# A change to a kernel

A Trainium2 kernel in raw Bass. Each change is traced through the code before it is run; then its result is given, and at the end why.

## The inputs

From the reference program:

~~~python
kernel_name = 'mk_early_fusion_d1_tok_img256_r4_eae486'
~~~

The reference program's inputs, by name, type and shape:

~~~text
x: float32 [32, 1, 64, 64]
txt: float32 [32, 128, 64]
L0_tok_weight: float32 [1600, 64]
L0_tok_bias: float32 [64]
L0_attn_Wq: float32 [64, 64]
L0_attn_Wk: float32 [64, 64]
L0_attn_Wv: float32 [64, 64]
L0_ffn_hl_w: float32 [4, 16, 64]
L0_ffn_hl_b: float32 [4, 16]
L0_ffn_wq: float32 [4, 4, 16, 16]
L0_ffn_wk: float32 [4, 16, 16]
L0_ffn_wv: float32 [4, 16, 16]
L0_ffn_gate_w: float32 [4, 4, 64]
L0_ffn_gate_b: float32 [4, 4]
L0_ffn_ln_g: float32 [16]
L0_ffn_ln_b: float32 [16]
L0_ffn_fc1_w: float32 [16, 16]
L0_ffn_fc1_b: float32 [16]
L0_ffn_fc2_w: float32 [16, 16]
L0_ffn_fc2_b: float32 [16]
L0_ffn_fnorm_g: float32 [16]
L0_ffn_fnorm_b: float32 [16]
L0_ffn_fgate_w: float32 [4, 64]
~~~

## The kernel

This version passes the check below. Parts that the changes do not touch are left out, as marked.

~~~python
import numpy as np
from contextlib import ExitStack
import concourse.bass as bass
from concourse import mybir
F32 = mybir.dt.float32
BF16 = mybir.dt.bfloat16
ALU = mybir.AluOpType
ACT = mybir.ActivationFunctionType
AX = mybir.AxisListType.X
B = 32
NTOK = 4
NTXT = 128
S = NTOK + NTXT
D = 64
NH, NE, HD = 4, 4, 16
HP = 32
PH, PW, STEP = 64, 25, 12
PW2 = (PW + 1) // 2
P = 128
MAIN = 128
TAIL = S - MAIN
DUO = 2
# ... lines 23 to 25 left out
NMASK = P + 2 * NE * P + S + DUO * TAIL
TILES = B + 1
ARENA = 14080
BUFS = 3
STACKS = 4
# ... lines 31 to 36 left out
HALF = QCOLS // 2
PCOLS = HALF + S
# ... lines 39 to 45 stand in the diff
CA = {}
C128 = {}
C64 = {}
def _columns(table, *parts):
    at = 0
    for name, n in parts:
        table[name] = (at, at + n)
        at += n
# ... lines 54 to 62 stand in the diff
CB = 8
CHUNKS = B // CB
# ... lines 65 to 82 stand in the diff
    def at(self, g, name):
        return g * len(self.order) + (self.order.index(name) + 1)
# ... lines 85 to 87 left out
V1 = Marks("sum inv gs g2 mix half mixed y")
V5 = Marks("z y2")
# ... lines 90 to 95 left out
    def at(self, name):
        return self.order.index(name) + 1
# ... lines 98 to 101 left out
class Chain:
    def __init__(self, eng, sem, base=0):
        self.eng, self.sem, self.base, self.n = eng, sem, base, 0
    def mark(self, ins):
        ins.then_inc(self.sem, 1)
        self.n += 1
# ... lines 108 to 114 stand in the diff
            return ctx.enter_context(nc.sbuf_tensor(name, shape, dt))
        def sem(name):
            return ctx.enter_context(nc.semaphore(name))
        arena = sb("arena", [P, ARENA])
        class Carve:
            def __init__(self, store, size):
                self.store, self.size, self.at = store, size, 0
            def take(self, rows, *shape):
# ... lines 123 to 128 left out
                    return a
                return a.rearrange("p (%s) -> p %s" % (" ".join(names), " ".join(names)), **dict(zip(names[1:], shape[1:])))
# ... lines 131 to 137 stand in the diff
            return k128[0:rows, a:b]
        def w(name):
            a, b = C64[name]
            return k64[:, a:b]
# ... lines 142 to 144 left out
        ident = ca_("ident")
# ... lines 146 to 229 left out
        sx_t = sb("sx_t", [P, B, TAIL])
        nz_t = sb("nz_t", [P, B, TAIL])
        u_tail = sb("u_tail", [P, NE, B, TAIL])
# ... lines 233 to 239 stand in the diff
        pT = late2.take(P, NH, NE * P)
        u_sb = late2.take(P, QCOLS)
        late = Carve(arena, ARENA)
# ... lines 243 to 256 stand in the diff
                self.lg = then(P, n, NE * NH)
                self.gm = then(P, n, NH)
                self.ginv = then(P, n, NH)
                self.g2 = then(P, n * NE * NH)
                self.om = then(P, n * NE, D)
                self.omh = then(P, n, 2, D)
                self.mixed = then(P, n, D)
                self.y = then(P, n, D)
                self.ysq = then(P, n, D)
                self.yn = then(P, n, D)
# ... lines 267 to 274 stand in the diff
                self.hp = then(P, n * NH, NH)
                self.hg = then(P, n, NH)
                self.hm = then(P, n)
                self.hinv = then(P, n)
        below = Carve(arena, B * D)
# ... lines 280 to 301 stand in the diff
        s_k64 = sem("s_k64")
        s_mk = sem("s_mk")
# ... lines 304 to 307 left out
        s_late = sem("s_late")
# ... lines 309 to 348 left out
        s_w2c = sem("s_w2c")
# ... lines 350 to 357 left out
        s_resid = sem("s_resid")
# ... lines 359 to 384 left out
        s_oc = sem("s_oc")
# ... lines 386 to 389 left out
        s_v1 = sem("s_v1")
# ... lines 391 to 395 left out
        s_fxT = sem("s_fxT")
        s_fc1 = sem("s_fc1")
# ... lines 398 to 403 stand in the diff
        s_csq2 = sem("s_csq2")
        s_cvar2 = sem("s_cvar2")
# ... lines 406 to 409 left out
        s_v8 = sem("s_v8")
        s_c_out = sem("s_c_out")
# ... lines 412 to 426 stand in the diff
            return v.rearrange("p (k j r) -> p k j r", j=DUO, r=DROWS)
        def duo_at(s):
# ... lines 429 to 436 left out
        def _(sp):
            sp.dma_start(xs2[0:PH], x.rearrange("b c r w -> r (b c) w")).then_inc(s_x_in, 16)
            for q in range(CHUNKS):
                rows = slice(q * CB, (q + 1) * CB)
                sp.dma_start(text[:, rows, :], txt[rows, :, :].rearrange("b t d -> t b d")).then_inc(s_txt[q], 16)
            def send_h1(i):
                if i == 0:
                    sp.wait_ge(s_h1, GROUPS)
                cols = slice(i * GB, (i + 1) * GB)
                sp.dma_start(h1c[NTOK:P, cols, :], h1t[0:P - NTOK, cols, :]).then_inc(s_h1_in, 16)
            def send_part(b, part, ready):
                p = b % BUFS
                sp.wait_ge(ready, b + 1)
                for i in range(PAIRS):
                    rows = slice(i * HD, (i + 1) * HD)
                    if Q_PART[i] == part:
                        sp.dma_start(qstack[b % STACKS][rows], parts[p][:, part, 0:HALF]).then_inc(stack_in[b % STACKS], 16)
                    if K_PART[i] == part:
                        sp.dma_start(kstack[b % STACKS][rows], parts[p][0:P:2, part, HALF:PCOLS]).then_inc(stack_in[b % STACKS], 16)
            def send_high(b):
                if b >= STACKS:
                    sp.wait_ge(s_p2, NH * (b - STACKS + 1))
# ... lines 459 to 462 left out
            def send_m(b):
                p = b % BUFS
                sp.wait_ge(s_mev, b + 1)
# ... lines 466 to 473 stand in the diff
                    first = min(first, B - 1)
                    sp.dma_start(out[first:first + n, 0:MAIN, :].rearrange("b t d -> t b d"), res[:, 0:n, :]).then_inc(s_c_out, 16)
            for b in range(BUFS):
                send_high(b)
                send_rest(b)
            def step_b(s):
                if BUFS <= s + 2 < B:
# ... lines 481 to 490 stand in the diff
            for s in range(LAST_STEP + 1):
                step_b(s)
            for part in DRAIN:
                if part is not None and part[1] == 8:
                    send_out(part[0])
            sp.wait_ge(s_c_out, 16 * (CGROUPS + 1))
        @block.gpsimd
        def _(pool):
            pool.dma_start(tokw_sb[:], tokw).then_inc(s_w_in, 16)
# ... lines 500 to 570 left out
            def c_affine(g):
# ... lines 572 to 575 left out
                pool.tensor_tensor(u.fo_g, u.fo, c("fn_g").unsqueeze(1).broadcast_to([P, u.n, D]), ALU.mult).then_inc(s_fo, 1)
                pool.wait_ge(s_fo, 2 * g + 1)
                pool.tensor_tensor(u.fo_b, u.fo_g, c("fn_b").unsqueeze(1).broadcast_to([P, u.n, D]), ALU.add).then_inc(s_fo, 1)
            def send_token(i):
                if i == 0:
                    pool.wait_ge(s_h1, GROUPS)
                    pool.wait_ge(s_kv, KV.at("h1"))
                if i < TAIL:
                    pool.dma_start(h1c[i:P:TAIL, B, :], h1t[P - NTOK + i:P - NTOK + i + 1]).then_inc(s_h1_tok, 16)
                else:
                    n = i - TAIL
                    pool.dma_start(h1c[n:n + 1, 0:B, :], h1k[n:P:NTOK, :]).then_inc(s_h1_tok, 16)
            def own_ends(p):
# ... lines 589 to 591 left out
                pool.tensor_tensor(pt_end[:], pt_row[:, MAIN:S].unsqueeze(1).broadcast_to([P, DUO, TAIL]),
                                   whose.rearrange("p (j t) -> p j t", j=DUO), ALU.mult).then_inc(s_end, 1)
            def step_b(s):
                if duo_at(s) is not None:
# ... lines 596 to 603 stand in the diff
                if BUFS <= s + 2 < B:
                    low(s + 2)
                g = c_at(s, 2)
# ... lines 607 to 634 left out
        def _(act):
# ... lines 636 to 649 left out
            def exps(g):
                for odd in range(2):
# ... lines 652 to 655 left out
                    for k in range(PAIRS_G):
                        act.activation(probs[g % 2][:, 2 * k + odd, :], banks[2 * (g % 2) + odd][:, k * S:(k + 1) * S], ACT.Exp,
                                       bias=nmax[g % 2][:, 2 * odd + k:2 * odd + k + 1]).then_inc(s_e, 1)
# ... lines 659 to 677 left out
            def sx_out(g):
                act.wait_ge(s_hl, g + 1)
                act.activation(sx_of(g * GB, GB).rearrange("p (k o t) -> p o k t", o=2, t=S)[:, :, :, NTOK:S],
                               banks[5][:, :].rearrange("p (o k t) -> p o k t", o=2, t=P), ACT.Identity,
                               bias=c("hl_b")).then_inc(s_hlc, 1)
# ... lines 683 to 705 left out
            def tok_sx():
                act.wait_ge(s_kp, KP.at("hl"))
                act.wait_ge(s_cst, 16 * N_CST)
                act.activation(sxT[:].rearrange("p (b t) -> p b t", t=S)[:, :, 0:NTOK],
                               banks[6][:, 0:P].rearrange("p (b n) -> p b n", n=NTOK), ACT.Identity,
                               bias=c("hl_b")).then_inc(s_ka, 1)
            def high(b):
                act.wait_ge(s_proj, b + 1)
                if b >= BUFS:
                    act.wait_ge(stack_in[(b - BUFS) % STACKS], 16 * SENDS * rounds(b - BUFS))
                act.activation(parts[b % BUFS][:, 0, :], proj_bank(b)[:, 0:PCOLS], ACT.Copy).then_inc(s_high, 1)
            def mid(b):
                act.wait_ge(s_rest, b + 1)
                act.activation(parts[b % BUFS][:, 1, :], rest[:], ACT.Copy).then_inc(s_mid, 1)
            act.wait_ge(s_k64, 16)
            act.activation(warm[:, 0:1], w("tok_b"), ACT.Gelu)
            for c_ in range(CHUNKS):
                square1(c_)
# ... lines 724 to 730 stand in the diff
            tok_out()
# ... lines 732 to 738 left out
            for s in range(STEPS):
                if s == 5:
                    act.wait_ge(s_cst, 16 * N_CST)
# ... lines 742 to 771 left out
            def tail_probs(p):
# ... lines 773 to 776 left out
                act.activation(ptT4[:], banks[7][0:DUO * TAIL, S + P:S + 2 * P], ACT.Copy).then_inc(s_ttc, 1)
            def m_out(b):
                act.wait_ge(s_mT, b + 1)
                if b > 0:
                    act.wait_ge(m_in[(b - 1) % STACKS], 16 * rounds(b - 1))
# ... lines 782 to 787 left out
            def values_out(b):
                act.wait_ge(s_val, b + 1)
                if b >= BUFS:
                    act.wait_ge(s_ut, (b - BUFS) // DUO + 1)
                ins = act.activation(va[b % BUFS][:, :, 0:HD], banks[6][:, 0:D].rearrange("t (n d) -> t n d", n=NH), ACT.Copy)
                if b % DUO == 1:
                    ins = act.activation(va_t[b // DUO % 2][:, :, 0:HD],
                                         banks[6][0:DUO * TAIL, D:2 * D].rearrange("t (n d) -> t n d", n=NH), ACT.Copy)
                ins.then_inc(s_vals, 1)
# ... lines 797 to 803 stand in the diff
                u = unit(g)
                act.wait_ge(s_v0, V0.at(g, "sub"))
                act.activation(u.lg, u.lg, ACT.Exp).then_inc(s_gexp, 1)
            def c_square1(g):
                u = unit(g)
                act.wait_ge(s_v1, V1.at(g, "y"))
                if reused(g):
                    act.wait_ge(s_cvar1, g)
                act.activation(u.ysq, u.y, ACT.Square, scale=float(HD) ** -0.5).then_inc(s_csq1, 1)
            def c_fxT(g):
                u = unit(g)
# ... lines 815 to 833 stand in the diff
                act.activation(u.ysq2, b5[:, :, 0:D], ACT.Square, scale=float(HD) ** -0.5).then_inc(s_csq2, 1)
            def c_hexp(g):
                u = unit(g)
                act.wait_ge(s_v7, V7.at(g, "sub"))
                act.activation(u.hg, u.hg, ACT.Exp).then_inc(s_hexp, 1)
            def c_part(s, k, do):
                g = c_at(s, k)
                if g is not None:
                    do(g)
            def step_b(s):
# ... lines 844 to 849 stand in the diff
                    high(s + 2)
                if p is not None:
# ... lines 852 to 862 left out
                    values_out(s)
# ... lines 864 to 875 stand in the diff
                elif k == 1:
                    c_square1(g)
                elif k == 3:
                    c_fxT(g)
# ... lines 880 to 885 stand in the diff
            def split_tails():
# ... lines 887 to 900 left out
        def _(dve):
            dve.memset(gmat2[:], 0.0).then_inc(s_late, 1)
            for p in range(BUFS):
                dve.memset(va[p][:], 1.0).then_inc(s_late, 1)
            for p in range(2):
                dve.memset(va_t[p][:], 1.0).then_inc(s_late, 1)
            for p in range(STACKS):
                dve.memset(kstack[p][ROWS:ROWS + PARTS, :, :], -1.0).then_inc(s_late, 1)
            dve.wait_ge(s_gm, 1)
# ... lines 910 to 919 stand in the diff
                return v.unsqueeze(2).broadcast_to([P, n, D])
            def center1(c_):
# ... lines 922 to 924 left out
                src = text[:, CB * c_:CB * (c_ + 1), :]
                a = ch.mark(dve.tensor_reduce(nsum1[:], src, axis=AX, op=ALU.add, negate=True))
                ch.need(a)
                dve.scalar_tensor_tensor(xn1[c_], spread(nsum1[:], CB), 1.0 / D, src, ALU.mult, ALU.add).then_inc(s_xc1, 1)
# ... lines 929 to 933 left out
            def scale1(c_):
                dve.wait_ge(s_rs1, c_ + 1)
                dve.tensor_tensor(xn1[c_], xn1[c_], spread(rstd1[c_ % 2][:], CB), ALU.mult).then_inc(s_xn1, 1)
            def v_out(c_, bank):
                dve.wait_ge(s_v, c_ + 1)
                dve.tensor_scalar(v_all[:, CB * c_:CB * (c_ + 1), 0:D], bank[:, :].rearrange("p (b d) -> p b d", d=D),
                                  float(D) ** -0.5, None, ALU.mult).then_inc(s_vc, 1)
# ... lines 941 to 956 left out
            def center2(g):
# ... lines 958 to 960 left out
                src = h1t[:, GB * g:GB * (g + 1), :]
# ... lines 962 to 1033 left out
            def take_rest(b):
# ... lines 1035 to 1037 left out
                dve.tensor_tensor(rest[:], proj_bank(b)[:, 0:PCOLS], parts[b % BUFS][:, 0, :], ALU.subtract).then_inc(s_rest, 1)
            def consts():
                dve.wait_ge(s_mk, 16)
                dve.tensor_copy(masks_sb[:], masks_f).then_inc(s_late, 1)
# ... lines 1042 to 1047 stand in the diff
                dve.tensor_copy(sx_rep[:], tails[:, 0:NH, :].unsqueeze(2).broadcast_to([P, NH, B, TAIL])).then_inc(s_rep, 1)
            center1(0)
# ... lines 1050 to 1131 left out
            def mask_tail(p):
# ... lines 1133 to 1135 left out
                two = slice(p * DUO, (p + 1) * DUO)
                dve.tensor_tensor(u_tail[:, :, two, :].rearrange("p e j t -> p j e t"),
                                  banks[7][:, S + 2 * P:S + 2 * P + DUO * DROWS].rearrange("p (j e t) -> p j e t", j=DUO, e=NE),
                                  nz_t[:, two, :].unsqueeze(2).broadcast_to([P, DUO, NE, TAIL]), ALU.mult).then_inc(s_utc, 1)
# ... lines 1140 to 1149 left out
            def c_gates1(g):
                u = unit(g)
# ... lines 1152 to 1158 stand in the diff
                need("rden")
                dve.tensor_tensor(u.pl.rearrange("p a (e n) -> p a e n", e=NE), o[:, :, D + NH:OC].rearrange("p a (e n) -> p a e n", e=NE),
                                  u.rden.unsqueeze(2).broadcast_to([P, u.n * NE, NE, NH]), ALU.mult).then_inc(s_v0, 1)
# ... lines 1162 to 1171 left out
            def c_mix(g):
                u = unit(g)
                def need(name):
                    dve.wait_ge(s_v1, V1.at(g, name))
                l4 = u.lg.rearrange("p t (e n) -> p t e n", e=NE)
                dve.wait_ge(s_gexp, g + 1)
                dve.tensor_reduce(u.gm, by_head(u.lg), axis=AX, op=ALU.add).then_inc(s_v1, 1)
                need("sum")
                dve.reciprocal(u.ginv, u.gm).then_inc(s_v1, 1)
                need("inv")
                dve.tensor_tensor(l4, l4, gates(u, u.ginv), ALU.mult).then_inc(s_v1, 1)
                need("gs")
                dve.tensor_tensor(u.g2, u.lg.rearrange("p t f -> p (t f)"), u.rden.rearrange("p a n -> p (a n)"), ALU.mult).then_inc(s_v1, 1)
                need("g2")
                dve.tensor_tensor(u.om.rearrange("p a (n d) -> p a n d", n=NH),
                                  tiles_of(g).rearrange("p t e f -> p (t e) f")[:, :, 0:D].rearrange("p a (n d) -> p a n d", n=NH),
                                  u.g2.rearrange("p (a n) -> p a n", n=NH).unsqueeze(3).broadcast_to([P, u.n * NE, NH, HD]),
                                  ALU.mult).then_inc(s_v1, 1)
                need("mix")
                o4 = u.om.rearrange("p (t e) d -> p t e d", e=NE)
                dve.tensor_tensor(u.omh, o4[:, :, 0:2], o4[:, :, 2:4], ALU.add).then_inc(s_v1, 1)
                need("half")
                dve.tensor_tensor(u.mixed, u.omh[:, :, 0], u.omh[:, :, 1], ALU.add).then_inc(s_v1, 1)
                need("mixed")
# ... lines 1196 to 1202 stand in the diff
            def spread(u, rs):
                return rs.unsqueeze(2).broadcast_to([P, u.n * NH, HD])
# ... lines 1205 to 1210 left out
            def c_norm1(g):
                u = unit(g)
                dve.wait_ge(s_crs1, 2 * g + 2)
                if reused(g):
                    dve.wait_ge(s_turn1, g)
                dve.tensor_tensor(u.yn.rearrange(heads, n=NH), u.y.rearrange(heads, n=NH), spread(u, u.rs_1), ALU.mult).then_inc(s_cyn1, 1)
# ... lines 1217 to 1232 stand in the diff
                u = unit(g)
                dve.wait_ge(s_csq2, g + 1)
# ... lines 1235 to 1237 left out
            def c_head_gates(g):
# ... lines 1239 to 1246 left out
                dve.tensor_tensor(u.hp.rearrange("p (t n) m -> p t n m", n=NH), u.yh[:, :, D:YC].rearrange("p t (n m) -> p t n m", n=NH),
                                  rs.rearrange("p (t n) m -> p t n m", n=NH), ALU.mult).then_inc(s_v7, 1)
# ... lines 1249 to 1278 left out
            def c_part(s, k, do):
                g = c_at(s, k)
                if g is not None:
                    do(g)
            def step_b(s):
# ... lines 1284 to 1304 left out
                if duo_at(s + 1) is not None:
                    tail_max(duo_at(s + 1))
# ... lines 1307 to 1322 stand in the diff
                    mask_out(B - 1)
                else:
                    drain(*part)
        @block.tensor
# ... lines 1327 to 1334 stand in the diff
            for i in range(PW2):
                mm = pe.matmul(banks[7][0:D, 0:P], tokw_sb[:, i, :], xs2[:, :, 2 * i:2 * i + STEP * (NTOK - 1) + 1:STEP],
# ... lines 1337 to 1344 left out
            def make_z(c_, bank):
                pe.wait_ge(s_txc, c_ + 1)
                pe.matmul(bank[:, :], gmat2[:], xnT[:, 4 * c_:4 * c_ + 4, 0:P], start=True, stop=True).then_inc(s_z, 1)
# ... lines 1348 to 1435 left out
            def tok_turned():
                pe.wait_ge(s_ka, KA.at("gelu"))
                pe.transpose(banks[7][:, P:P + D], tokT[:], ident[0:D, 0:D]).then_inc(s_kp, 1)
            def tok_keys():
                pe.wait_ge(s_kv, KV.at("xn"))
                pe.transpose(banks[7][:, 2 * P:3 * P], k_xn[:].rearrange("p o d -> p (o d)"), ident).then_inc(s_kp, 1)
            def tok_z():
                pe.wait_ge(s_kv, KV.at("xTt"))
                pe.matmul(banks[7][:, 3 * P:3 * P + D], gmat2[:], xnT[:, :, P:S], start=True, stop=True)
                pe.matmul(banks[7][:, 3 * P + D:4 * P], k_xnT[:], w("wv"), start=True, stop=True).then_inc(s_kp, 1)
            def tok_v():
                pe.wait_ge(s_zc, 2)
                for g in range(GROUPS):
                    n = NTOK * GB
# ... lines 1450 to 1456 stand in the diff
            turn_tokens(2, banks[2])
            turn_tokens(3, banks[3])
# ... lines 1459 to 1470 left out
            for s in range(STEPS):
# ... lines 1472 to 1490 left out
                if s == 5:
                    pe.wait_ge(s_kv, KV.at("xn2"))
                    pe.transpose(banks[6][0:D, 0:P], k_xn2[:], ident).then_inc(s_kp, 1)
                if s == 6:
# ... lines 1495 to 1501 stand in the diff
                if s == 10:
# ... lines 1503 to 1518 left out
            def pass1(b, k):
# ... lines 1520 to 1526 left out
                bank = banks[k % 2]
                blocks = range(NH * NE // 2) if k == 0 else range((k - 1) * NE, k * NE)
                first, keys = (0, LH) if k == 0 else (MAIN, MAIN)
# ... lines 1530 to 1539 left out
            def pass2(b, n):
# ... lines 1541 to 1547 left out
                bank = banks[2 + n % 2]
# ... lines 1549 to 1554 left out
            def weigh_b(b):
                pe.wait_ge(s_ex, NH * (b + 1))
                pe.wait_ge(s_vals, b + 1)
                if b > 0:
                    pe.wait_ge(s_oc, b)
                for n in range(NH):
                    mm = pe.matmul(banks[4][HP * n:HP * (n + 1), :], va[b % BUFS][:, n, :], pT[:, n, :], start=True, stop=True)
                mm.then_inc(s_av, 1)
            def turn_out(i):
# ... lines 1564 to 1568 left out
                bank = banks[0] if i == TAIL_TILE else banks[4]
                for e in range(NE):
                    src = u_sb[:, (e // 2) * HALF + e % 2:(e // 2 + 1) * HALF:2] if i != TAIL_TILE else u_tail[:, e].rearrange("p b t -> p (b t)")
                    mm = pe.matmul(bank[:, e * OC:(e + 1) * OC], src, c("wo")[:, e * OC:(e + 1) * OC], start=True, stop=True)
                mm.then_inc(s_tT, 1)
            def tail_scores(b):
# ... lines 1575 to 1583 left out
                for n in range(NH):
                    rows = slice(HP * n, HP * (n + 1))
# ... lines 1586 to 1614 left out
            def c_turn1(g, s):
# ... lines 1616 to 1623 stand in the diff
                pe.wait_ge(s_fxT, g + 1)
# ... lines 1625 to 1642 stand in the diff
                    c_turn1(g, B + 1)
# ... lines 1644 to 1651 stand in the diff
                if g is not None:
                    do(g, s)
            def before(s, k, sem_, n=1):
                g = c_at(s - 1, k)
                if g is not None:
                    pe.wait_ge(sem_, n * (g + 1))
            def step_b(s):
# ... lines 1659 to 1682 left out
                if s < B:
# ... lines 1684 to 1692 stand in the diff
                if 0 <= s - 1 < B - 1:
                    tail_scores(s - 1)
# ... lines 1695 to 1700 stand in the diff
                c_part(s, 5, c_center2)
            pe.wait_ge(s_rest, BUFS)
            pass1(0, 0)
            pe.wait_ge(s_resid, 2)
            pass1(0, 1)
            pass1(0, 2)
            pe.wait_ge(s_hlc, GROUPS)
            project_tails()
            for s in range(LAST_STEP + 1):
# ... lines 1710 to 1716 stand in the diff
def laid_out(i):
    f = np.float32
    h = {n: np.asarray(v) for n, v in i.items()}
    c128 = np.zeros((P, N128), f)
    ca = np.zeros((P, NA), f)
    c64 = np.zeros((D, N64), f)
    def at(name, table=C128, dst=c128):
        a, b = table[name]
        return dst[:, a:b]
    at("ident", CA, ca)[:] = np.eye(P, dtype=f)
    at("same", CA, ca)[:] = np.kron(np.eye(B, dtype=f), np.ones((NTOK, NTOK), f))
    masks = np.zeros((P, NMASK), f)
    tmask = masks[:, P + 2 * NE * P:]
    wq = at("wq").reshape(P, NE // 2, P)
    wq_t = at("wq_t").reshape(P, NE, D)
# ... lines 1732 to 1739 stand in the diff
        at("hl_b")[r, 0] = h["L0_ffn_hl_b"][n]
        at("hl_b")[HP * n + HD, 0] = 1.0
        at("hl_even", CA, ca)[0:D, r] = h["L0_ffn_hl_w"][n].T
        at("hl_odd", CA, ca)[D:P, r] = h["L0_ffn_hl_w"][n].T
        for e in range(NE):
# ... lines 1745 to 1754 left out
            for e2 in range(NE):
                wo[r, e, D + NH + e2 * NH + n] = h["L0_ffn_gate_w"][n, e2, e * HD:(e + 1) * HD]
                wo[HP * n + HD, 0, D + NH + e2 * NH + n] = h["L0_ffn_gate_b"][n, e2]
# ... lines 1758 to 1772 stand in the diff
    at("wv", C64, c64)[:] = h["L0_attn_Wv"].T
# ... lines 1774 to 1783 left out
    rows = masks[:, P:P + NE * P].reshape(P, NE, MAIN)[:, :, LH:]
    cols = masks[:, P + NE * P:P + 2 * NE * P].reshape(P, NE // 2, 2, LH, 2)
    for k in range(P):
        rows[k, :, k // 2 + 1:] = BIG
# ... lines 1788 to 1794 stand in the diff
    nc = bacc.Bacc("TRN2", target_bir_lowering=False, num_devices=1)
# ... lines 1796 to 1803 left out
~~~

## The check

Each version is built for the chip and then run in the instruction-level simulator with its race detector on. The run must end, and the outputs must be finite and agree with the reference within bounds. A version can fail by a data race, a semaphore race, a deadlock, NaN or inf, wrong values, a read of memory that it has not written, or a refusal by the build. The simulator fills memory that was never written with NaN and refuses most reads of bytes that still belong to an earlier tile.

## Change 1, to the kernel above

~~~diff
--- before.py
+++ after.py
@@ -39,7 +39,7 @@
 SENDS = 2 * PAIRS
 LH = MAIN // 2
 P1 = 3
-RING = 9
+RING = 8
 OC = D + NH + NE * NH
 YC = D + NH * NH
 BIG = -3e38
@@ -54,9 +54,10 @@
     return at
 NA = _columns(CA, ("ident", P), ("same", P), ("wv2", P), ("hl_even", P), ("hl_odd", P))
 N128 = _columns(C128, ("hl_b", 1), ("wq", NE // 2 * P), ("wq_t", NE * D), ("wk", P), ("wv", D),
-                ("sel", NH * D), ("wo", NE * OC), ("fn_g", D), ("fn_b", D))
-N64 = _columns(C64, ("wv", D), ("aq", P), ("ak", D), ("fc1", D), ("fg", NH), ("fg_of", NH * NH), ("center", D), ("fnb_all", P),
-               ("fc1_b", 1), ("tok_b", 1), ("ln_g", 1), ("ln_b", 1), ("fn_g", 1))
+                ("sel", NH * D), ("wo", NE * OC), ("fn_g", D), ("fn_b", D), ("fc1", P), ("fc2", P), ("w2", 2 * (D + NH * NH)),
+                ("fc1_b", 1), ("fc2_b", 1), ("ln_g", 1), ("ln_b", 1))
+N64 = _columns(C64, ("wv", D), ("aq", P), ("ak", D), ("fg", NH), ("fg_of", NH * NH), ("center", P), ("fnb_all", P),
+               ("tok_b", 1), ("fn_g", 1))
 GB = 4
 GROUPS = B // GB
 PAIRS_G = GB // 2
@@ -65,18 +66,21 @@
 VC = D + 1
 ZSTEP = HP + 2 * NTOK
 PSTEP = HP + NTOK
-GT = 3
-CGROUPS = 12
-STEADY = 10
+GT = 4
+STEADY = 7
+SIZES = (GT,) * STEADY + (2, 2, 1)
+CGROUPS = len(SIZES)
+FIRST = tuple(sum(SIZES[:g]) for g in range(CGROUPS))
 TAIL_TILE = B - 1
+TAIL_GROUP = CGROUPS - 2
 C_SLOTS = 9
 def slot_step(g, k):
-    return GT * g + GT + 1 + k
+    return FIRST[g] + SIZES[g] + 1 + k
 LAST_STEP = B
 LAST_DUO = DUOS - 1
-DRAIN = ((7, 8), (8, 5), (9, 2), (10, 0), None, (8, 6), (9, 3), (10, 1), (11, 0), (8, 7), (9, 4), (10, 2), (11, 1),
-         (8, 8), (9, 5), (10, 3), (11, 2), (9, 6), (10, 4), (11, 3), (9, 7), (10, 5), (11, 4), (9, 8), (10, 6), (11, 5),
-         (10, 7), (11, 6), (10, 8), (11, 7), (11, 8))
+DRAIN = ((7, 2), (8, 0), None, (6, 4), (7, 3), (8, 1), (9, 0), (6, 5), (7, 4), (8, 2), (9, 1), (6, 6), (7, 5), (8, 3),
+         (9, 2), (6, 7), (7, 6), (8, 4), (9, 3), (6, 8), (7, 7), (8, 5), (9, 4), (7, 8), (8, 6), (9, 5), (8, 7), (9, 6),
+         (8, 8), (9, 7), (9, 8))
 class Marks:
     def __init__(self, order):
         self.order = order.split()
@@ -108,7 +112,7 @@
         return self.n
     def need(self, n):
         self.eng.wait_ge(self.sem, self.base + n)
-def fusion_kernel(nc, x, txt, tokw, ca, c128, c64, fc2, masks, out, dbg=None):
+def fusion_kernel(nc, x, txt, tokw, ca, c128, c64, masks, out, dbg=None):
     ctx = ExitStack()
     with ctx:
         def sb(name, shape, dt=F32):
@@ -131,7 +135,6 @@
         kA = sb("kA", [P, NA])
         k128 = sb("k128", [P, N128])
         k64 = sb("k64", [D, N64])
-        fc2_sb = sb("fc2_sb", [D + 1, D])
         masks_sb = sb("masks_sb", [P, NMASK], BF16)
         def c(name, rows=P):
             a, b = C128[name]
@@ -233,7 +236,7 @@
         sx_rep = sb("sx_rep", [P, NH, B, TAIL])
         resid = sb("resid", [P, 2, D])
         h1c = sb("h1c", [P, TILES, D])
-        w2 = sb("w2", [D, YC])
+        gate2 = sb("gate2", [P, NH * NH])
         fg_g = sb("fg_g", [D, NH * NH])
         hgb = sb("hgb", [P, NH])
         late2 = Carve(o_flat, 10240)
@@ -243,14 +246,17 @@
         class Unit:
             def __init__(self, first, then, n):
                 self.n = n
-                self.y2T = first(D, n * P)
+                self.rows = P if n > 1 else D
+                self.blocks = max(1, n // 2)
+                rows, wide = self.rows, self.blocks * P
+                self.y2T = first(rows, wide)
                 self.yh = first(P, n, YC)
                 self.ysq2 = first(P, n, D)
                 self.fo = first(P, n, D)
                 self.fo_g = first(P, n, D)
                 self.fo_b = first(P, n, D)
                 self.fo_h = first(P, n, D)
-                self.res = first(P, n, D)
+                self.res = then(P, n, D)
                 self.rden = then(P, n * NE, NH)
                 self.pl = then(P, n * NE, NE * NH)
                 self.lgh = then(P, n, 2, NE * NH)
@@ -267,8 +273,9 @@
                 self.var_1 = then(P, n * NH)
                 self.eps_1 = then(P, n * NH)
                 self.rs_1 = then(P, n * NH)
-                self.fxT = then(D, n * P)
-                self.hT = then(D + 1, n * P)
+                self.fxT = then(rows, wide)
+                self.hT = then(rows, wide)
+                self.zT = then(rows, wide)
                 self.var_2 = then(P, n * NH)
                 self.eps_2 = then(P, n * NH)
                 self.rs_2 = then(P, n * NH)
@@ -280,22 +287,11 @@
         late.take(P, B * D)
         o_ring = late.take(P, RING, NE, OC)
         steady = Unit(below.take, late.take, GT)
-        two = Unit(late2.take, late2.take, 2)
-        one = Unit(late2.take, late2.take, 1)
+        ends = [Unit(room.take, room.take, n) for n, room in zip(SIZES[STEADY:], (late2, late2, late))]
         def unit(g):
-            return steady if g < STEADY else (two, one)[g - STEADY]
-        def first_of(g):
-            return GT * min(g, STEADY) + 2 * (g > STEADY)
+            return steady if g < STEADY else ends[g - STEADY]
         def reused(g):
             return 0 < g < STEADY
-        def turned_bank(g):
-            return (banks[6], banks[2], banks[3])[max(0, g - STEADY + 1)]
-        def center_bank(g):
-            return (banks[5], banks[1], banks[7])[max(0, g - STEADY + 1)]
-        def h1_of(g):
-            if g < STEADY:
-                return h1c[:, GT * g:GT * (g + 1), :]
-            return h1c[:, B - 2:B + 1:2, :] if g == STEADY else h1c[:, B - 1:B, :]
         banks = [ctx.enter_context(nc.psum_tensor(f"bank{i}", [P, 512], F32)) for i in range(8)]
         s_cst = sem("s_cst")
         s_ca = sem("s_ca")
@@ -398,6 +394,7 @@
         s_relu = sem("s_relu")
         s_hid = sem("s_hid")
         s_fc2 = sem("s_fc2")
+        s_biased = sem("s_biased")
         s_v5 = sem("s_v5")
         s_c2 = sem("s_c2")
         s_yh = sem("s_yh")
@@ -412,15 +409,33 @@
         stack_in = [sem(f"s_stack_in{i}") for i in range(STACKS)]
         m_in = [sem(f"s_m_in{i}") for i in range(STACKS)]
         block = ctx.enter_context(nc.Block())
-        N_CST = 2
+        N_CST = 1
         N_H1 = GROUPS
         STEPS = GROUPS + 5
         def c_at(s, k):
-            g, left = divmod(s - slot_step(0, k), GT)
-            return g if left == 0 and 0 <= g < STEADY and s <= LAST_STEP else None
+            if s > LAST_STEP:
+                return None
+            found = [g for g in range(CGROUPS - 2) if slot_step(g, k) == s]
+            return found[0] if found else None
+        def of(g, loop_bank, at, wide):
+            bank = banks[loop_bank] if g < STEADY else banks[1 + g - STEADY]
+            at = 0 if g < STEADY else at
+            return bank[0:unit(g).rows, at:at + wide]
+        def at_turn(g):
+            return of(g, 6, 0, unit(g).blocks * P)
+        def at_hidden(g):
+            return of(g, 5, P, unit(g).blocks * P)
+        def at_second(g):
+            return of(g, 6, 2 * P, unit(g).blocks * P)
+        def at_centre(g):
+            return (banks[5] if g < STEADY else banks[1 + g - STEADY])[:, 0:unit(g).n * YC]
+        def h1_of(g):
+            if g < TAIL_GROUP:
+                return h1c[:, FIRST[g]:FIRST[g] + SIZES[g], :]
+            return h1c[:, B - 2:B + 1:2, :] if g == TAIL_GROUP else h1c[:, B - 1:B, :]
         def tiles_of(g):
-            at = first_of(g) % RING
-            return o_ring[:, at:at + unit(g).n]
+            at = FIRST[g] % RING
+            return o_ring[:, at:at + SIZES[g]]
         def duos(v):
             return v.rearrange("p (k j r) -> p k j r", j=DUO + 1, r=DROWS)[:, :, 0:DUO + 1:DUO, :]
         def by_duo(v):
@@ -466,8 +481,8 @@
                 sp.dma_start(qstack[b % STACKS][ROWS:ROWS + PARTS], mpartsT[:]).then_inc(m_in[b % STACKS], 16)
             def send_out(g):
                 sp.wait_ge(s_v8, V8.at(g, "res"))
-                first, n, res = first_of(g), unit(g).n, unit(g).res
-                if g == STEADY:
+                first, n, res = FIRST[g], SIZES[g], unit(g).res
+                if g == TAIL_GROUP:
                     sp.dma_start(out[first:first + 1, 0:MAIN, :].rearrange("b t d -> t b d"), res[:, 0:1, :]).then_inc(s_c_out, 16)
                     sp.dma_start(out[:, MAIN:S, :], res[:, 1, :]).then_inc(s_c_out, 16)
                 else:
@@ -481,10 +496,10 @@
                     send_high(s + 2)
                 if s < B:
                     send_m(s)
+                if s < GROUPS:
+                    send_h1(s)
                 if BUFS <= s + 2 < B:
                     send_rest(s + 2)
-                if 1 <= s <= GROUPS:
-                    send_h1(s - 1)
                 g = c_at(s, 8)
                 if g is not None:
                     send_out(g)
@@ -596,8 +611,9 @@
                     own_ends(duo_at(s))
                 if s < B:
                     nonzero(s)
-                if 1 <= s <= TAIL + NTOK:
+                if 1 <= s <= TAIL:
                     send_token(s - 1)
+                    send_token(TAIL + s - 1)
                 g = c_at(s, 7)
                 if g is not None:
                     c_affine(g)
@@ -724,7 +740,6 @@
             tok_gelu()
             act.dma_start(k128[:], c128).then_inc(s_cst, 16)
             act.dma_start(masks_f, masks).then_inc(s_mk, 16)
-            act.dma_start(fc2_sb[:], fc2).then_inc(s_cst, 16)
             act.activation(warm[:, 1:2], w("tok_b"), ACT.Exp)
             turned(0, banks[0])
             turned(1, banks[1])
@@ -797,7 +812,7 @@
             def tile_out(i):
                 act.wait_ge(s_tT, i + 1)
                 if i >= RING:
-                    act.wait_ge(s_v1, V1.at(i // GT - RING // GT, "mix"))
+                    act.wait_ge(s_v1, V1.at((i - RING) // GT, "mix"))
                 bank = banks[0] if i == TAIL_TILE else banks[4]
                 act.activation(o_ring[:, i % RING], bank[:, 0:NE * OC].rearrange("p (e f) -> p e f", e=NE), ACT.Copy).then_inc(s_oc, 1)
             def c_gexp(g):
@@ -815,19 +830,25 @@
                 act.wait_ge(s_turn1, g + 1)
                 if reused(g):
                     act.wait_ge(s_v5, V5.at(g - 1, "y2"))
-                act.activation(u.fxT, turned_bank(g)[0:D, 0:u.n * P], ACT.Identity, bias=w("ln_b"), scale=w("ln_g")).then_inc(s_fxT, 1)
+                act.activation(u.fxT, at_turn(g), ACT.Identity, bias=c("ln_b", u.rows), scale=c("ln_g", u.rows)).then_inc(s_fxT, 1)
             def c_relu(g):
                 u = unit(g)
                 act.wait_ge(s_fc1, g + 1)
                 if reused(g):
                     act.wait_ge(s_fc2, g)
-                act.activation(u.hT[0:D], center_bank(g)[0:D, 0:u.n * P], ACT.Relu, bias=w("fc1_b")).then_inc(s_relu, 1)
+                act.activation(u.hT, at_hidden(g), ACT.Relu, bias=c("fc1_b", u.rows)).then_inc(s_relu, 1)
+            def c_biased(g):
+                u = unit(g)
+                act.wait_ge(s_fc2, g + 1)
+                if reused(g):
+                    act.wait_ge(s_v5, V5.at(g - 1, "z"))
+                act.activation(u.zT, at_second(g), ACT.Identity, bias=c("fc2_b", u.rows)).then_inc(s_biased, 1)
             def c_yh(g):
                 u = unit(g)
                 act.wait_ge(s_c2, g + 1)
                 if reused(g):
                     act.wait_ge(s_v7, V7.at(g - 1, "yn"))
-                b5 = center_bank(g)[:, 0:u.n * YC].rearrange("p (t f) -> p t f", t=u.n)
+                b5 = at_centre(g).rearrange("p (t f) -> p t f", t=u.n)
                 act.activation(u.yh, b5, ACT.Copy).then_inc(s_yh, 1)
                 if reused(g):
                     act.wait_ge(s_cvar2, g)
@@ -844,6 +865,7 @@
                 p = duo_at(s)
                 if p is not None:
                     exp_tail(p)
+                c_part(s - 1, 4, c_biased)
                 c_part(s - 1, 5, c_yh)
                 c_part(s - 1, 3, c_relu)
                 if BUFS <= s + 2 < B:
@@ -864,12 +886,12 @@
                 if 0 <= s - 1 < B:
                     exp_main(s - 1, 2)
                     exp_main(s - 1, 3)
-                if s == B:
-                    tile_out(TAIL_TILE)
                 c_part(s, 0, c_gexp)
                 c_part(s, 1, c_square1)
                 c_part(s, 3, c_fxT)
                 c_part(s, 7, c_hexp)
+                if s == B:
+                    tile_out(TAIL_TILE)
             def drain(g, k):
                 if k == 0:
                     c_gexp(g)
@@ -880,6 +902,7 @@
                 elif k == 4:
                     c_relu(g)
                 elif k == 5:
+                    c_biased(g)
                     c_yh(g)
                 elif k == 7:
                     c_hexp(g)
@@ -910,10 +933,9 @@
             dve.wait_ge(s_late, 1)
             for h in range(2):
                 dve.tensor_copy(gmat2[h * D:(h + 1) * D, h * D:(h + 1) * D], banks[6][h * D:(h + 1) * D, 0:D]).then_inc(s_gmc, 1)
-            dve.tensor_copy(w2[:, 0:D], w("center")).then_inc(s_w2c, 1)
             dve.tensor_scalar(fg_g[:], w("fg_of"), w("fn_g"), None, ALU.mult).then_inc(s_w2c, 1)
             dve.wait_ge(s_w2, 1)
-            dve.tensor_copy(w2[:, D:YC], banks[5][0:D, 0:NH * NH]).then_inc(s_w2c, 1)
+            dve.tensor_copy(gate2[:], banks[5][:, 0:NH * NH]).then_inc(s_w2c, 1)
             dve.tensor_copy(hgb[:], banks[5][:, NH * NH:NH * NH + NH]).then_inc(s_w2c, 1)
             ch = Chain(dve, s_dve_a)
             def spread(v, n):
@@ -1042,6 +1064,9 @@
                 dve.wait_ge(s_cst, 16 * N_CST)
                 dve.tensor_scalar(c("wq"), c("wq"), float(HD) ** 0.5, None, ALU.mult).then_inc(s_late, 1)
                 dve.tensor_scalar(c("wq_t"), c("wq_t"), float(HD) ** 0.5, None, ALU.mult).then_inc(s_late, 1)
+                for h in range(2):
+                    rows = slice(h * D, (h + 1) * D)
+                    dve.tensor_copy(c("w2")[rows, h * YC + D:(h + 1) * YC], gate2[rows, :]).then_inc(s_late, 1)
             def first_tails():
                 tails = sxT[:].rearrange("p (b t) -> p b t", b=B)[:, :, MAIN:S]
                 dve.wait_ge(s_hlc, 1)
@@ -1152,7 +1177,7 @@
                 def need(name):
                     dve.wait_ge(s_v0, V0.at(g, name))
                 o = tiles_of(g).rearrange("p t e f -> p (t e) f")
-                dve.wait_ge(s_oc, first_of(g) + u.n)
+                dve.wait_ge(s_oc, FIRST[g] + u.n)
                 if reused(g):
                     dve.wait_ge(s_v1, V1.at(g - 1, "y"))
                 dve.reciprocal(u.rden, o[:, :, D:D + NH]).then_inc(s_v0, 1)
@@ -1196,7 +1221,7 @@
                 if reused(g):
                     dve.wait_ge(s_cyn1, g)
                 dve.wait_ge(s_resid, 2)
-                n = u.n - (g == STEADY)
+                n = u.n - (g == TAIL_GROUP)
                 if n < u.n:
                     dve.tensor_tensor(u.y[:, n], u.mixed[:, n], resid[:, 1], ALU.add)
                 dve.tensor_tensor(u.y[:, 0:n], u.mixed[:, 0:n], resid[:, 0:1].broadcast_to([P, n, D]), ALU.add).then_inc(s_v1, 1)
@@ -1217,16 +1242,16 @@
             def c_hidden(g):
                 u = unit(g)
                 dve.wait_ge(s_relu, g + 1)
-                dve.scalar_tensor_tensor(u.hT[0:D], u.fxT, 0.0, u.hT[0:D], ALU.not_equal, ALU.mult).then_inc(s_hid, 1)
+                dve.scalar_tensor_tensor(u.hT, u.fxT, 0.0, u.hT, ALU.not_equal, ALU.mult).then_inc(s_hid, 1)
             def c_second(g):
                 u = unit(g)
-                dve.wait_ge(s_fc2, g + 1)
+                dve.wait_ge(s_biased, g + 1)
                 if g == 0:
                     dve.wait_ge(s_h1_in, 16 * N_H1)
                     dve.wait_ge(s_h1_tok, 16 * (TAIL + NTOK))
-                else:
+                elif reused(g):
                     dve.wait_ge(s_c2, g)
-                dve.scalar_tensor_tensor(u.y2T, u.fxT, 0.0, turned_bank(g)[0:D, 0:u.n * P], ALU.not_equal, ALU.mult).then_inc(s_v5, 1)
+                dve.scalar_tensor_tensor(u.y2T, u.fxT, 0.0, u.zT, ALU.not_equal, ALU.mult).then_inc(s_v5, 1)
                 dve.wait_ge(s_v5, V5.at(g, "z"))
                 dve.tensor_tensor(u.y2T, u.y2T, u.fxT, ALU.add).then_inc(s_v5, 1)
             def c_var2(g):
@@ -1307,16 +1332,12 @@
                 c_part(s, 0, c_gates1)
             def drain(g, k):
                 (c_gates1, c_mix, c_var1, c_norm1, c_hidden, c_second, c_var2, c_head_gates, c_result)[k](g)
-            dve.memset(steady.hT[D:D + 1, :], 1.0).then_inc(s_resid, 1)
             for k in range(P1):
                 row_max(0, k)
             split_max(0)
             dve.wait_ge(s_tsplit, M4.at(0, "high"))
             dve.tensor_tensor(by_duo(trest[:]), by_duo(banks[3][0:D, :]), duos(tparts[:, 0, :]), ALU.subtract).then_inc(s_tsplit, 1)
             for s in range(LAST_STEP + 1):
-                if s == B - 2:
-                    dve.memset(two.hT[D:D + 1, :], 1.0).then_inc(s_resid, 1)
-                    dve.memset(one.hT[D:D + 1, :], 1.0).then_inc(s_resid, 1)
                 step_b(s)
             for part in DRAIN:
                 if part is None:
@@ -1327,8 +1348,8 @@
         def _(pe):
             pe.wait_ge(s_k64, 16)
             pe.matmul(banks[6][:, 0:D], w("aq"), w("ak"), start=True, stop=True).then_inc(s_gm, 1)
-            pe.wait_ge(s_w2c, 2)
-            pe.matmul(banks[5][0:D, 0:NH * NH], w("center"), fg_g[:], start=True, stop=True)
+            pe.wait_ge(s_w2c, 1)
+            pe.matmul(banks[5][:, 0:NH * NH], w("center"), fg_g[:], start=True, stop=True)
             pe.matmul(banks[5][:, NH * NH:NH * NH + NH], w("fnb_all"), w("fg"), start=True, stop=True).then_inc(s_w2, 1)
             pe.wait_ge(s_x_in, 32)
             pe.wait_ge(s_w_in, 16)
@@ -1450,7 +1471,7 @@
                     mm = pe.matmul(banks[6][0:n, g * D:(g + 1) * D], k_xnT[:, g * n:(g + 1) * n], w("wv"), start=True, stop=True)
                 mm.then_inc(s_kp, 1)
             pe.wait_ge(s_gmc, 2)
-            pe.wait_ge(s_w2c, 4)
+            pe.wait_ge(s_w2c, 3)
             turn_tokens(0, banks[0])
             turn_tokens(1, banks[1])
             tok_turned()
@@ -1495,7 +1516,7 @@
                     pe.wait_ge(s_ka, KA.at("turn2c"))
                     pe.matmul(banks[6][:, 0:P], ca_("hl_even")[0:D, :], k_xn2T[:], start=True, stop=True).then_inc(s_kp, 1)
                 if s == 7:
-                    pe.wait_ge(s_late, 4 + BUFS + 2 + STACKS)
+                    pe.wait_ge(s_late, 6 + BUFS + 2 + STACKS)
                     pe.wait_ge(s_ka, KA.at("sx"))
                 if s in (7, 8, 9):
                     project(s - 7)
@@ -1616,8 +1637,8 @@
                 u = unit(g)
                 pe.wait_ge(s_cyn1, g + 1)
                 bank6_free(s)
-                for t in range(u.n):
-                    mm = pe.transpose(turned_bank(g)[0:D, t * P:(t + 1) * P], u.yn[:, t, :], ident)
+                for j in range(u.blocks):
+                    mm = pe.transpose(at_turn(g)[:, j * P:(j + 1) * P], u.yn[:, 2 * j:min(u.n, 2 * j + 2), :].rearrange("p t d -> p (t d)"), ident)
                 mm.then_inc(s_turn1, 1)
             def c_first(g, s):
                 u = unit(g)
@@ -1625,18 +1646,20 @@
                 pe.wait_ge(s_rest, min(s + 2, B))
                 if reused(g):
                     pe.wait_ge(s_csq2, g)
-                pe.matmul(center_bank(g)[0:D, 0:u.n * P], w("fc1"), u.fxT, start=True, stop=True).then_inc(s_fc1, 1)
+                pe.matmul(at_hidden(g), c("fc1", u.rows)[:, 0:u.rows], u.fxT, start=True, stop=True).then_inc(s_fc1, 1)
             def c_second(g, s):
                 u = unit(g)
                 pe.wait_ge(s_hid, g + 1)
                 bank6_free(s)
-                pe.matmul(turned_bank(g)[0:D, 0:u.n * P], fc2_sb[:], u.hT, start=True, stop=True).then_inc(s_fc2, 1)
+                pe.matmul(at_second(g), c("fc2", u.rows)[:, 0:u.rows], u.hT, start=True, stop=True).then_inc(s_fc2, 1)
             def c_center2(g, s):
                 u = unit(g)
                 pe.wait_ge(s_v5, V5.at(g, "y2"))
                 bank5_free(s)
-                for t in range(u.n):
-                    mm = pe.matmul(center_bank(g)[:, t * YC:(t + 1) * YC], u.y2T[:, t * P:(t + 1) * P], w2[:], start=True, stop=True)
+                wide = min(2, u.n) * YC
+                for j in range(u.blocks):
+                    mm = pe.matmul(at_centre(g)[:, j * wide:(j + 1) * wide], u.y2T[:, j * P:(j + 1) * P], c("w2", u.rows)[:, 0:wide],
+                                   start=True, stop=True)
                 mm.then_inc(s_c2, 1)
             def drain(g, k):
                 if k == 3:
@@ -1644,8 +1667,7 @@
                 elif k == 4:
                     c_first(g, B + 1)
                 elif k == 5:
-                    if slot_step(g, 4) > LAST_STEP:
-                        c_second(g, B + 1)
+                    c_second(g, B + 1)
                     c_center2(g, B + 1)
             def c_part(s, k, do):
                 g = c_at(s, k)
@@ -1684,9 +1706,7 @@
                     turn_max(s)
                 if s < B:
                     before(s, 3, s_fxT)
-                    g = c_at(s - 1, 4)
-                    if g is not None:
-                        pe.wait_ge(s_v5, V5.at(g, "z"))
+                    before(s, 4, s_biased)
                     project_values(s)
                 if 0 <= s - 1 < B:
                     pass2(s - 1, 2)
@@ -1695,6 +1715,7 @@
                 if 0 <= s - 1 < B:
                     pass2(s - 1, 3)
                 if s == B:
+                    weigh_b(B - 1)
                     turn_out(TAIL_TILE)
                 c_part(s, 3, c_turn1)
                 c_part(s, 4, c_second)
@@ -1710,7 +1731,6 @@
                 step_b(s)
             for part in DRAIN:
                 if part is None:
-                    weigh_b(B - 1)
                     turn_out(B)
                 else:
                     drain(*part)
@@ -1732,8 +1752,7 @@
     wk, wv = at("wk"), at("wv")
     sel = at("sel").reshape(P, NH, D)
     wo = at("wo").reshape(P, NE, OC)
-    fc1 = at("fc1", C64, c64)
-    fc2 = np.zeros((D + 1, D), f)
+    fc1, fc2, w2 = at("fc1"), at("fc2"), at("w2")
     center = np.eye(HD, dtype=f) - f(1.0 / HD)
     for n in range(NH):
         r, k = slice(HP * n, HP * n + HD), slice(HD * n, HD * (n + 1))
@@ -1758,15 +1777,18 @@
         wk[r, 2 * n::2 * NH] = h["L0_ffn_wk"][n].T
         wv[r, k] = h["L0_ffn_wv"][n].T
         sel[r, n, k] = center
-        at("center", C64, c64)[k, k] = center
+        for o in (0, D):
+            at("center", C64, c64)[k, o + HD * n:o + HD * (n + 1)] = center
         at("fg_of", C64, c64)[k, n * NH:(n + 1) * NH] = h["L0_ffn_fgate_w"][:, k].T
         at("fnb_all", C64, c64)[k, :] = h["L0_ffn_fnorm_b"][:, None]
-        fc1[k, k] = h["L0_ffn_fc1_w"].T
-        fc2[k, k] = h["L0_ffn_fc2_w"].T
-        fc2[D, k] = h["L0_ffn_fc2_b"]
-        at("fc1_b", C64, c64)[k, 0] = h["L0_ffn_fc1_b"]
-        for name, src in (("ln_g", "ln_g"), ("ln_b", "ln_b"), ("fn_g", "fnorm_g")):
-            at(name, C64, c64)[k, 0] = h["L0_ffn_" + src]
+        at("fn_g", C64, c64)[k, 0] = h["L0_ffn_fnorm_g"]
+        for o in range(2):
+            r, z = slice(o * D + HD * n, o * D + HD * (n + 1)), slice(o * YC + HD * n, o * YC + HD * (n + 1))
+            fc1[r, r] = h["L0_ffn_fc1_w"].T
+            fc2[r, r] = h["L0_ffn_fc2_w"].T
+            w2[r, z] = center
+            for name in ("fc1_b", "fc2_b", "ln_g", "ln_b"):
+                at(name)[r, 0] = h["L0_ffn_" + name]
         at("fn_g")[:, k] = h["L0_ffn_fnorm_g"]
         at("fn_b")[:, k] = h["L0_ffn_fnorm_b"]
     at("tok_b", C64, c64)[:, 0] = h["L0_tok_bias"]
@@ -1788,7 +1810,7 @@
         for high in range(2):
             cols[k, :, high, 0:max(0, k - high * LH)] = BIG
     return {"x": h["x"], "txt": h["txt"], "tokw": taps.reshape(P, PW2, D), "ca": ca, "c128": c128, "c64": c64,
-            "fc2": fc2, "masks": masks}
+            "masks": masks}
 def kernel(**inputs):
     import concourse.bacc as bacc
     from concourse.bass_utils import run_bass_kernel_spmd as run
~~~

### Trace

1. The diff, hunk by hunk:
- `RING` 9 to 8, the slots of `o_ring`.
- `C128` gains `fc1`, `fc2`, `w2` and four bias or scale columns. `C64` loses `fc1`, `fc1_b`, `ln_g`, `ln_b`, and `center` widens to P.
- `GT=4`, `STEADY=7`, `SIZES`, `CGROUPS`, `FIRST`, `TAIL_GROUP`, `slot_step` and `DRAIN` are new or rewritten.
- `fc2_sb` and its DMA go, so `N_CST` is 1. `w2` becomes `gate2`.
- `Unit`: transposed buffers hold two tiles per 128 columns, `zT` is added, `res` comes from `then`. The end units come from `late2`, `late2`, `late`.
- `c_at` searches groups 0 to CGROUPS-3. `at_turn`, `at_hidden`, `at_second`, `at_centre` choose banks 6, 5 or 1 to 3.
- Semaphore `s_biased` and the ACT function `c_biased` are added.
- SP and Pool: `send_h1` runs one step earlier, `send_token` goes two per step.
- ACT: ring wait and `tile_out(TAIL_TILE)` position.
- DVE: `gate2`, copies into `c("w2")`, `c_second` on `zT`; the ones memsets go.
- PE: paired transposes and block-diagonal matmuls; `weigh_b(B - 1)` moves to step B.
- Host tables follow.

2. Group tables. `SIZES` is seven 4s, then 2, 2, 1: a sum of 28 + 5 = 33 = `TILES`. `CGROUPS` = 10. `FIRST` = 0, 4, 8, 12, 16, 20, 24, 28, 30, 32, and `TAIL_GROUP` = 8. Group 8 holds tiles 30 and 31, where 31 is `TAIL_TILE`. Group 9 holds tile 32, which `min(first, B - 1)` sends to row 31. `h1_of(8)` takes columns 30 and 32, and `h1_of(9)` takes 31. The numbering is consistent.

3. Ring. Does any group wrap? `FIRST % 8` gives 0 or 4 for the steady ones, then 4, 6, 0, with sizes 4, 2, 2, 1, so all slices stay inside 8 slots. Reuse: `V1.at((i - RING) // GT, "mix")` for i=8 names group 0, for i=31 group 5 (tile 23), for i=32 group 6 (tile 24). Each is the group that owns the overwritten slot. Mix of group 0 falls at step 6, before tile 8 is needed, so this wait is satisfiable.

4. Carves. Steady `first`: 256 + 320 + 256 + 4·256 = 1856 words, against `below` of 32·64 = 2048. In `late`: 2048 + 8·4·84 = 4736, plus the steady `then` buffers: 64+256+128+64+16+16+64+1024+512+4·256+48+3·256+48+64+16+4+4+256 = 4376, together 9112 of 14080 words. The one-tile unit fits in the remaining 4968. `late2` depends on `QCOLS`, whose line is left out.

5. Constants. Net SBUF growth in the printed lines is 424−4 = 420 words in `k128`, −3 in `k64` (−64+64−3), +16 for `gate2`, −64 and −80 for the removed buffers: 289 words, about 1.2 KB. The whole total cannot be formed from the printed lines. The `w2` gate columns are filled by two DVE copies that each increment `s_late`: one gmat memset, one mask copy, two scalings, two copies make 6, plus BUFS + 2 + STACKS, which is exactly the PE wait at step 7. The center columns arrive with the DMA that `s_cst` counts.

6. `s_w2c`: one increment from `fg_g`, one each from `gate2` and `hgb`: 3. PE waits for 1 before the product and for 3 later. `w("center")` is now [64, 128] as stationary, so the output covers 128 partitions of bank 5 and `gate2` is defined on all rows.

7. Schedule in the loop. `slot_step(g, k) = FIRST[g] + SIZES[g] + 1 + k`, and `c_at` returns None for s > 32.
- g=0: 5+k, so k=8 at step 13.
- g=4: 21+k, so k=8 at step 29.
- g=5: 25+k, so k=7 at step 32 and k=8 at step 33.
- g=6: 29+k, so k=0..3 in the loop and k=4 at 33.
- g=7: 31+k, so k=0 and 1 in the loop and k=2 at 33.
The drain must therefore supply (5,8), (6,4..8), (7,2..8), (8,0..8), (9,0..8).

8. Does `DRAIN` supply these? The tuple reads `(7, 2), (8, 0), None, (6, 4), (7, 3), (8, 1), (9, 0), (6, 5) ...` and ends `(8, 8), (9, 7), (9, 8)`. Entries with k=8 are (6,8), (7,8), (8,8), (9,8). No entry has group 5. For comparison, the old schedule had 3g+4+k: g=7 reached k=8 at step 33, and the old tuple began `(7, 8)`. The stage that fell past step 32 was listed there and now is not.

9. Could another path run stage 8 of group 5? SP's loop takes `g = c_at(s, 8)` for s in 0..32, and the other caller is `if part is not None and part[1] == 8: send_out(part[0])`. Both are printed, and neither yields group 5. DVE's call of `c_result` in the loop lies in left-out lines, but its drain tuple also lacks it; the SP count does not depend on that.

10. SP's final wait. `sp.wait_ge(s_c_out, 16 * (CGROUPS + 1))` asks for 176. Sends in the loop: groups 0 to 4, five DMAs. In the drain: group 6 one, group 7 one, group 8 two (tail branch), group 9 one: five. Total 10·16 = 160. No later DMA adds 16, so SP waits for ever. The old count was groups 0 to 6 in the loop, 7 to 11 in the drain plus the extra tail send: 13·16 = 208 = 16·(12+1), which agrees with the passing code.

11. An earlier stall is also likely. `send_out(6)` waits for `V8.at(6, "res")`, a count that includes all marks of group 5. If DVE skips `c_result(5)`, `s_v8` ends at least a group short, and the last group's target is never reached. Either way SP cannot finish.

12. Remaining places. `c_biased` waits for `s_fc2`, and `c_second` for `s_biased`; in the drain, k=5 issues PE `c_second`, ACT `c_biased`, DVE `c_second`, then PE `c_center2` on `y2`: no cycle. End groups use banks 1, 2 and 3 at column 0; `at_hidden`, `at_second` and `at_centre` of one group alias, but turn is read by `s_fxT`, hidden by `s_relu` through `s_hid`, and second by `s_biased` through `s_v5`, each before the next write. Pool's tokens still total TAIL + NTOK = 8, with `send_token(0)` first doing the waits. Some PE bank-free lines are left out and give no verdict.

13. Weighing: the missing (5, 8) holds on every schedule, leaving output rows 20 to 23 unsent and a semaphore target at least 16 above what can be reached. No certain earlier fault appears in the printed lines. The expected failure is a hang.

Verdict before the run: it deadlocks (chance of passing: 3 in 100).

### Result

The version deadlocked.

~~~text
DeadlockException: Deadlock detected!
simulate(): machine quiescent with 39 timeline(s) still parked — deadlock:
  core 0 I-1066: parked on SemWait { wait: SyncWait { sync_type: semaphore, id: 211, ant_name: Some("s_v7"), wait_mode: sem_ge_imm, wait_value: Some(42), wait_reg: None }, receive_overhead_ns: 8 }
  core 0 I-2419: parked on SemWait { wait: SyncWait { sync_type: semaphore, id: 211, ant_name: Some("s_v7"), wait_mode: sem_ge_imm, wait_value: Some(41), wait_reg: None }, receive_overhead_ns: 8 }
  core 0 I-4111: parked on SemWait { wait: SyncWait { sync_type: semaphore, id: 214, ant_name: Some("s_v8"), wait_mode: sem_ge_imm, wait_value: Some(29), wait_reg: None }, receive_overhead_ns: 7 }
[cut]
~~~

## Trying a fix

Steps 8 to 11 found it: `DRAIN` lacks (5, 8). The wait on `s_v8` for 29 likely stands on group 5's missing marks; the message is cut after it. The repair lists (5, 8) first, before group 6 reaches stages 5 and 7.

~~~diff
--- before.py
+++ after.py
@@ -79,5 +79,5 @@
 LAST_STEP = B
 LAST_DUO = DUOS - 1
-DRAIN = ((7, 2), (8, 0), None, (6, 4), (7, 3), (8, 1), (9, 0), (6, 5), (7, 4), (8, 2), (9, 1), (6, 6), (7, 5), (8, 3),
+DRAIN = ((5, 8), (7, 2), (8, 0), None, (6, 4), (7, 3), (8, 1), (9, 0), (6, 5), (7, 4), (8, 2), (9, 1), (6, 6), (7, 5), (8, 3),
          (9, 2), (6, 7), (7, 6), (8, 4), (9, 3), (6, 8), (7, 7), (8, 5), (9, 4), (7, 8), (8, 6), (9, 5), (8, 7), (9, 6),
          (8, 8), (9, 7), (9, 8))
~~~

With (5, 8) both DVE and SP finish group 5, and the sends become five in the loop and six in the drain, 11 times 16 = 176, the value SP waits for. Stage 8 of each group still precedes stage 7 of the next. Stage 7 of group 5 ran at step 32, so no cycle arises. The risk is a race or a wrong value in the end units that the hang hid, partly in left-out lines. Chance of passing: 88 in 100.

The patched version passed the check.

The pass confirms that a drain entry for stage 8 of group 5 ends the deadlock; the patched version was not run on a chip. It cures the fault: DVE and SP now run the skipped stage and send, and no part of the change is taken back. Which marks the waits for 41, 42 and 29 name stays a guess at left-out lines. `(5, 8)` might also stand right after `None` in `DRAIN`; that order too rests on left-out lines.

## Why change 1 failed

The rule comes from the code: every stage of every group must run once, in the loop or in `DRAIN`, because `V7` and `V8` waits are counted through all earlier groups. Before the change the tuple opened with `(7, 8)`, the stage that had fallen on step 33, and so kept both the marks and the sends whole. A chip would hang too (not run), since the Trainium skill's page "Debugging Trainium Hangs" names unsatisfiable semaphore waits as a cause.

The trace in hindsight. The forecast was right, by the right cause. Steps 7 and 8 decided it. Recounted, the 160 against 176 of step 10 holds, as do 9112 words in step 4 and the `s_late` count of 6 in step 5. Step 5 is false in "424−4 = 420 words in `k128`": nothing is subtracted there; 128 + 128 + 160 + 4 = 420, so its total of 289 stands. Step 12 is false where it puts the end groups' areas all at column 0 and says that `at_hidden`, `at_second` and `at_centre` alias: `at = 0 if g < STEADY else at` keeps the offset for end groups, so hidden starts at column 128 and second at 256. The centre area starts at 0, over the turn area; in a two-tile group its 160 columns also cover the first 32 of hidden, and it never meets second. The order of reads and writes that the step gives still covers these overlaps. Step 10's final wait is a bound that alone would hang; step 11's earlier stall fits the parked `s_v7` and `s_v8` waits better. The patched version's pass settles in the simulator the left-out `late2` size and bank-free lines. No second fault showed.

To carry over. When group sizes or the step formula change beside a hand-written drain table, list every group and stage whose step lies past the loop's last one and tick each against the table, then compare the number of sends with the final semaphore wait.
